# A change to a kernel

A Trainium2 kernel in Tile for eight cores. Each change is traced through the code before it is run; then its result is given, and at the end why.

## The inputs

From the reference program:

~~~python
kernel_name = 'mk_recurrent_d1_jaxref_r2_92911a'
~~~

The reference program's inputs, by name, type and shape, before any split over the cores:

~~~text
L0_attn_x: bfloat16 [4, 1024, 1024]
L0_attn_Wq: bfloat16 [1024, 1024]
L0_attn_Wk: bfloat16 [256, 1024]
L0_attn_Wv: bfloat16 [256, 1024]
L0_attn_Wo: bfloat16 [1024, 1024]
L0_ffn_in_gamma: bfloat16 [1024]
L0_ffn_in_beta: bfloat16 [1024]
L0_ffn_agg_w: bfloat16 [1024, 1024]
L0_ffn_agg_b: bfloat16 [1024]
L0_ffn_pn_gamma: bfloat16 [1024]
L0_ffn_pn_beta: bfloat16 [1024]
L0_ffn_d1_w: bfloat16 [1024, 4096]
L0_ffn_d1_b: bfloat16 [4096]
L0_ffn_d2_w: bfloat16 [4096, 1024]
L0_ffn_d2_b: bfloat16 [1024]
L0_ffn_bc_w: bfloat16 [1024, 1024]
L0_ffn_bc_b: bfloat16 [1024]
L0_ffn_gate_w: bfloat16 [1024, 1024]
L0_ffn_gate_b: bfloat16 [1024]
L0_ffn_out_gamma: bfloat16 [1024]
L0_ffn_out_beta: bfloat16 [1024]
~~~

## The kernel

This version passes the check below. Parts that the changes do not touch are left out, as marked.

~~~python
import numpy as np
import concourse.bass as bass
import concourse.tile as tile
from concourse import bass_isa, mybir
from concourse.masks import make_identity
from concourse.libnrt import (
    PhysicalAddress,
    get_dma_mask_from_physical,
    logical_to_physical_core_id,
)
F32 = mybir.dt.float32
BF16 = mybir.dt.bfloat16
AF = mybir.ActivationFunctionType
OP = mybir.AluOpType
AX = mybir.AxisListType
RED = bass_isa.ReduceOp
ENG = mybir.EngineType
# ... lines 18 to 27 left out
        "L0_ffn_agg_b": ("hbm",),
        "L0_ffn_d1_w": (None, ALL8),
        "L0_ffn_d1_b": (ALL8,),
        "L0_ffn_d2_w": (ALL8, None),
        "L0_ffn_bc_w": (None, "hbm"),
        "L0_ffn_bc_b": ("hbm",),
        "L0_ffn_gate_w": (None, "hbm"),
        "L0_ffn_gate_b": ("hbm",),
        "L0_ffn_out_gamma": ("hbm",),
        "L0_ffn_out_beta": ("hbm",),
    }
def route(arm, rank):
    lg = arm.logical
    dst = logical_to_physical_core_id(lg - lg % 8 + rank, arm.node_id_4, trn_type="TRN2")
    pa = PhysicalAddress.from_phys(dst)
    return pa, get_dma_mask_from_physical(arm.pa.phys, dst)
def bits(mask):
    return bin(mask).count("1")
def pick(mask, n):
    out, got = 0, 0
    for e in range(16):
        if mask >> e & 1 and got < n:
            out |= 1 << e
            got += 1
    return out
def kernel(tc, ins, outs):
    nc = tc.nc
    out = outs[0]
    i = {k.replace("L0_attn_", "").replace("L0_ffn_", ""): v for k, v in ins.items()}
    i = {k: v[:] for k, v in i.items()}
    x = i["x"]
    x = x.rearrange("b t c -> (b t) c")
    V, S, G, T, SP = nc.vector, nc.scalar, nc.gpsimd, nc.tensor, nc.sync
    eye = nc.inline_tensor(
        np.repeat(np.repeat(np.eye(4, dtype=np.float32), 2, axis=0)[:, None, :], 128, axis=1), name="eye4"
    )
    gat = nc.dram_tensor("gat", [4, 1024, 1024], BF16)
    from contextlib import ExitStack
    with ExitStack() as es:
# ... lines 67 to 87 stand in the diff
        xv = x.rearrange("(t p) c -> p t c", p=128)
        wq_n = const.tile([128, 4, 1024], BF16, name="wq_n", tag="natA")
        wk_n = const.tile([128, 1024], BF16, name="wk_n")
        wv_n = const.tile([128, 1024], BF16, name="wv_n")
        wo_n = const.tile([128, 4, 2, 512], BF16, name="wo_n")
        gw = const.tile([128, 8, 512], BF16, name="gw")
        aw = const.tile([128, 8, 512], BF16, name="aw", tag="natB")
        d1 = const.tile([128, 8, 512], BF16, name="d1", tag="d1")
        d2 = const.tile([128, 4, 1024], BF16, name="d2", tag="d2")
        bw = const.tile([128, 8, 512], BF16, name="bw")
        xh = const.tile([128, 8, 512], BF16, name="xh")
        kp = lambda w: w.rearrange("(k p) o -> p k o", p=128)
        gam = const.tile([128, 512], BF16, name="gam")
        bet = const.tile([128, 512], BF16, name="bet")
        rowv = lambda a: a.rearrange("(o f) -> o f", o=1)
        held = []
        def ld(o, in_):
            d = SP.dma_start(out=o, in_=in_)
            if held:
                tc.add_manual_dep(d.ins, held[0].ins.name, mybir.DependencyInfo(mybir.DependencyClass.Sync, mybir.DependencyReason.DATA), reason="keep the DMA queues short for the send")
            return d
        def load(o, in_, n):
            step = 8 // n
            for k in range(0, 8, step):
                ld(o[:, k : k + step], in_[:, k : k + step])
        def ld_x(t):
            ld(xt[:, t, :], xv[:, t, :])
        xr8 = const.tile([8, 128], BF16, name="xr8")
        ld(xr8[:], x[1023, :].rearrange("(k p) -> k p", p=128))
        load(aw[:], kp(i["agg_w"]), 4)
        ld_x(0)
        ld_x(1)
        ld(wk_n[:], i["Wk"])
        ld_x(2)
        ld_x(3)
        ld(wv_n[:], i["Wv"])
        wqv = i["Wq"].rearrange("(o p) c -> p o c", p=128)
        for o in range(4):
            ld(wq_n[:, o, :], wqv[:, o, :])
# ... lines 127 to 132 left out
        def loads3():
# ... lines 134 to 139 left out
            ld(gam[:], rowv(i["out_gamma"]).broadcast_to([128, 512]))
            ld(bet[:], rowv(i["out_beta"]).broadcast_to([128, 512]))
# ... lines 142 to 149 left out
        at = {}
# ... lines 151 to 170 left out
        def ps_s(shape, dt, name):
            return pp.tile(shape, dt, tag="S", bufs=2, name=name)
        def ps_acc(shape, dt, name):
            return pp.tile(shape, dt, tag="acc", bufs=2, name=name)
        def ps_mm(shape, dt, name):
            return pp.tile(shape, dt, tag="mm", bufs=1, name=name)
        alt = {"on": True, "k": 0}
        def ps_b(shape, dt, name):
            alt["k"] ^= 1
            if alt["k"] and (alt["on"] or not chain):
                return (ps_ch if not chain else ps_acc)(shape, dt, name)
            return ps_mm(shape, dt, name)
        def ps_ch(shape, dt, name):
            return pp.tile(shape, dt, tag="ch", bufs=1, name=name)
        prmT = const.tile([128, 48], F32, name="prmT")
        def params():
            ptp = ps_s([128, 48], BF16, "ptp")
# ... lines 188 to 190 left out
        perblk = lambda a, n: a.rearrange("p (k o) -> p k o", o=1).broadcast_to([128, a.shape[1], n])
# ... lines 192 to 201 left out
        def ln_tile(t):
            st = work.tile([128, 2, 6], F32, name="st")
            for k in range(2):
                bn = V.bn_stats(out=st[:, k, :], in_=xt[:, t, k * 512 : k * 512 + 512])
                tc.add_manual_dep(bn.ins, first_ops[0].ins.name, mybir.DependencyInfo(mybir.DependencyClass.NoSync, mybir.DependencyReason.DATA), reason="the chain's start goes first")
            V.bn_aggr(out=mr[:, t, :], in_=st[:])
# ... lines 208 to 210 left out
            V.tensor_scalar(out=xn_t[:], in0=xt[:, t, :], scalar1=mr[:, t, 0:1], scalar2=mr[:, t, 1:2], op0=OP.subtract, op1=OP.mult)
            ps = ps_s([128, 8, 128], BF16, "tps")
# ... lines 213 to 215 left out
        def w_tr(src, dst):
            ps = ps_s([128, 8, 128], BF16, "tps")
# ... lines 218 to 226 left out
        def chain_ln(t2, n, dst, eps, twice=False):
            V.tensor_tensor(out=t2[:, 1], in0=t2[:, 0], in1=t2[:, 0], op=OP.mult)
            ps = ps_ch([128, 16 * n], F32, "cps")
            T.matmul(ps[:], lhsT=inv_n[:], rhs=t2.rearrange("p a k b -> p (a k b)"), start=True, stop=True)
            sm = work.tile([128, 2, n], F32, name=f"sm_{n}")
            V.tensor_reduce(out=sm[:], in_=ps[:].rearrange("p (a k b) -> p a b k", a=2, k=8), axis=AX.X, op=OP.add)
            m2 = work.tile([128, n], F32, name=f"m2_{n}")
            V.tensor_tensor(out=m2[:], in0=sm[:, 0], in1=sm[:, 0], op=OP.mult)
            if twice:
                V.tensor_tensor(out=m2[:], in0=sm[:, 1], in1=m2[:], op=OP.subtract)
                V.tensor_scalar(out=m2[:], in0=m2[:], scalar1=1.0 + eps[1], scalar2=eps[0] * eps[1], op0=OP.mult, op1=OP.add)
# ... lines 238 to 240 left out
            V.tensor_tensor(out=dst, in0=t2[:, 0], in1=sm[:, 0].rearrange("p (o b) -> p o b", o=1).broadcast_to([128, 8, n]), op=OP.subtract)
            return m2
        chain = []
        def stage(gap, cost):
            return lambda f: chain.append((gap, cost, f))
        def stats_mm(t2, n):
            V.tensor_tensor(out=t2[:, 1], in0=t2[:, 0], in1=t2[:, 0], op=OP.mult)
            ps = ps_ch([128, 16 * n], F32, "cps")
            T.matmul(ps[:], lhsT=inv_n[:], rhs=t2.rearrange("p a k b -> p (a k b)"), start=True, stop=True)
            sm = work.tile([128, 2, n], F32, name=f"sm_{n}")
            V.tensor_reduce(out=sm[:], in_=ps[:].rearrange("p (a k b) -> p a b k", a=2, k=8), axis=AX.X, op=OP.add)
            m2 = work.tile([128, n], F32, name=f"m2_{n}")
            V.tensor_tensor(out=m2[:], in0=sm[:, 0], in1=sm[:, 0], op=OP.mult)
            return sm, m2
        bcol = lambda a, k: a.rearrange("p (o b) -> p o b", o=1).broadcast_to([128, k, a.shape[1]])
# ... lines 256 to 261 left out
        def _():
            xps = ps_ch([128, 8], BF16, "xps")
# ... lines 264 to 266 left out
        def _():
            sm, m2 = stats_mm(xl2[:], 1)
            V.tensor_tensor(out=m2[:], in0=sm[:, 1], in1=m2[:], op=OP.subtract)
            V.tensor_scalar(out=m2[:], in0=m2[:], scalar1=1.0 + 1e-6, scalar2=1e-11, op0=OP.mult, op1=OP.add)
# ... lines 271 to 273 left out
            V.scalar_tensor_tensor(out=xz[:], in0=xz[:], scalar=m2[:, 0:1], in1=perblk(P("in_gamma"), 1), op0=OP.mult, op1=OP.mult)
# ... lines 275 to 277 left out
        def _():
            aps = ps_ch([128, 4], F32, "aps")
# ... lines 280 to 285 left out
        def _():
            ats = ps_ch([4, 128], F32, "ats")
            T.transpose(ats[:], asb[:], identf[:])
            V.tensor_copy(out=atb[:], in_=ats[:])
            inc = cc.remote_dma_broadcast_einops(r_agg[:], atb[:], remote_sem=s_agg, repeat="R p f -> S p R f")
            held[:] = [cc.last_trigger]
            loads2()
            held[:] = []
            cc.wait_inc(s_agg, inc, acquire=[r_agg[:]])
# ... lines 295 to 297 left out
        def _():
            tps = ps_ch([128, 8, 4], F32, "thp")
# ... lines 300 to 305 left out
        def chain_step(step):
# ... lines 307 to 310 left out
            def _():
                sm, m2 = stats_mm(th2[:], 4)
                V.tensor_tensor(out=tz[:], in0=th, in1=bcol(sm[:, 0], 8), op=OP.subtract)
                V.tensor_tensor(out=tT[:], in0=tz[:], in1=perblk(P("pn_gamma"), 4), op=OP.mult)
# ... lines 315 to 318 left out
            if step == 0:
                @stage(0.3, 0.8)
                def _():
                    V.tensor_copy(out=pnb[:], in_=P("pn_beta"))
                    fps = ps_s([128, 4], F32, "fps")
# ... lines 324 to 329 left out
            def _():
                hps = ps_ch([128, 4, 4], F32, "hps")
# ... lines 332 to 335 left out
                V.tensor_tensor(out=hs[:], in0=hps[:], in1=bcol(rstd[0][:], 4), op=OP.mult)
# ... lines 337 to 341 left out
            def _():
                ops = ps_ch([128, 8, 4], F32, "ops")
# ... lines 344 to 348 left out
            def _():
                tp2 = ps_ch([32, 128], BF16, "tp2")
                T.transpose(tp2[:], o32[:], ident[:])
                V.tensor_copy(out=ob[:], in_=tp2[:])
                inc = cc.remote_dma_broadcast_einops(r_d2[step][:], ob[:], remote_sem=s_d2[step], repeat="R p f -> S p R f")
                if step == 0:
                    held[:] = [cc.last_trigger]
                    loads3()
                    held[:] = []
                cc.wait_inc(s_d2[step], inc, acquire=[r_d2[step][:]])
            @stage(4.3, 0.3)
            def _():
                rps = ps_ch([128, 8, 4], F32, "rps")
# ... lines 362 to 368 left out
        def _():
            tsel = const.tile([128, 8, 4], F32, name="tsel")
            V.tensor_tensor(out=tsel[:], in0=th, in1=sel[:].rearrange("p (o b) -> p o b", o=1).broadcast_to([128, 8, 4]), op=OP.mult)
            town = const.tile([128, 8], F32, name="town")
            V.tensor_reduce(out=town[:], in_=tsel[:], axis=AX.X, op=OP.add)
            trep = const.tile([128, 8, 128], BF16, name="trep")
            V.tensor_copy(out=trep[:], in_=perblk(town[:], 128))
            bps = ps_ch([128, 512], F32, "bps")
# ... lines 377 to 379 left out
            V.tensor_scalar(out=BCh[:], in0=bps[:], scalar1=0.5, scalar2=None, op0=OP.mult)
# ... lines 381 to 387 left out
        def parts(alloc, mms, done, cost):
            st = {}
            def unit(j):
                if j == 0:
                    st["ps"] = alloc()
                for f in mms[j : j + 3]:
                    f(st["ps"])
                if j + 3 >= len(mms):
                    done(st["ps"])
            return [(cost * min(3, len(mms) - j), lambda j=j: unit(j)) for j in range(0, len(mms), 3)]
        def proj_k(c):
            return parts(
                lambda: ps_b([128, 512], F32, "kps"),
                [lambda ps, k=k: T.matmul(ps[:], lhsT=wkT[:, k, :], rhs=xnT[:, k, c * 512 : c * 512 + 512], start=k == 0, stop=k == 7) for k in range(8)],
                lambda ps: S.copy(out=kT[:, c * 512 : c * 512 + 512], in_=ps[:]), 0.27)
        def proj_v(c):
            def mm(ps, t):
                for k in range(8):
                    T.matmul(ps[:, t], lhsT=xnT[:, k, (c * 4 + t) * 128 : (c * 4 + t) * 128 + 128], rhs=wvT[:, k, :], start=k == 0, stop=k == 7)
            def done(ps):
                S.copy(out=va[:, c * 4 : c * 4 + 4, :, 0:64], in_=ps[:])
                if c == 0:
                    G.tensor_copy(out=vs[0:4], in_=va[0:4, 0])
            return parts(lambda: ps_b([128, 4, 2, 64], F32, "vps"), [lambda ps, t=t: mm(ps, t) for t in range(4)], done, 0.5)
        def proj_q(c, o):
            return parts(
                lambda: ps_b([128, 512], F32, "qps"),
                [lambda ps, k=k: T.matmul(ps[:], lhsT=wqT[:, k, o, :, :].rearrange("p a d -> p (a d)"), rhs=xnT[:, k, c * 512 : c * 512 + 512], start=k == 0, stop=k == 7) for k in range(8)],
                lambda ps: (evac if c == 0 else S.copy)(qT[:, o, c * 512 : c * 512 + 512], ps[:]), 0.27)
        def wq_tr(ob):
            ps = ps_s([128, 8, 128], BF16, "tps")
            for k in range(8):
                T.transpose(ps[:, k, :], wq_n[:, ob, k * 128 : k * 128 + 128], ident[:])
            o0, half = (2 * ob) % 4, ob // 2
            evac(wqT[:, :, o0 : o0 + 2, half, :], ps[:].rearrange("p k (a d) -> p k a d", a=2))
        m_diag = const.tile([128, 128], BF16, name="m_diag")
        G.memset(m_diag[:], 1.0)
        G.affine_select(out=m_diag[:], in_=m_diag[:], pattern=[[1, 128]], compare_op=OP.is_ge, fill=0.0, base=0, channel_multiplier=-1)
# ... lines 426 to 441 stand in the diff
            groups = []
            for s in seg:
                for g in groups:
                    if sum(x[2] for x in g) + s[2] <= 4:
                        g.append(s)
                        break
                else:
                    groups.append([s])
# ... lines 450 to 456 stand in the diff
                n = sum(s[2] for s in grp) * 128
                sc = ps_s([128, 2, 512], F32, "sc")
                pos = 0
                for kb, t0, nt, sink in grp:
                    for e in range(2):
                        T.matmul(sc[:, e, pos : pos + nt * 128], lhsT=kT[e * 64 : e * 64 + 64, kb * 128 : kb * 128 + 128], rhs=qT[e * 64 : e * 64 + 64, o, t0 * 128 : (t0 + nt) * 128], start=True, stop=True)
                    pos += nt * 128
                pt = work.tile([128, 2, 512], BF16, name="pt", bufs=4)
                S.activation(out=pt[:, :, 0:n], in_=sc[:, :, 0:n], func=AF.Exp, scale=0.125)
                def masks():
                    if ("m", id(grp)) in st:
                        return
                    st["m", id(grp)] = True
                    dve(0.4)
                    pos = 0
                    for kb, t0, nt, sink in grp:
                        for t in range(t0, t0 + nt):
                            blk = pt[:, :, pos : pos + 128]
                            m = m_diag if t == kb else m_band0 if kb == 0 else m_band
                            if sink or kb < t < kb + 4:
                                pass
                            elif c >= 1:
                                V.tensor_tensor(out=blk, in0=blk, in1=m[:].rearrange("p (o f) -> p o f", o=1).broadcast_to([128, 2, 128]), op=OP.mult)
                            elif t == kb:
                                G.affine_select(out=blk, in_=blk, pattern=[[0, 2], [1, 128]], compare_op=OP.is_ge, fill=0.0, base=0, channel_multiplier=-1)
                            elif t == kb + 4 and kb == 0:
                                G.tensor_tensor(out=blk, in0=blk, in1=m_band0[:].rearrange("p (o f) -> p o f", o=1).broadcast_to([128, 2, 128]), op=OP.mult)
                            elif t == kb + 4:
                                G.affine_select(out=blk, in_=blk, pattern=[[0, 2], [-1, 128]], compare_op=OP.is_gt, fill=0.0, base=0, channel_multiplier=1)
                            pos += 128
                st["f", id(grp)] = masks
                if clock["man"]:
                    after(0.9, masks)
                else:
                    masks()
# ... lines 492 to 504 stand in the diff
                            T.matmul(acc[:, tt, e, :], lhsT=pt[:, e, pos : pos + 128], rhs=rhs, start=not st["begun"], stop=left[tt] == 0, skip_group_check=True)
                            st["begun"] = True
# ... lines 507 to 518 stand in the diff
                    norm()
            for gi, grp in enumerate(groups):
                n = sum(s[2] for s in grp)
                units.append((0.2 + n * 0.08, lambda grp=grp: scores(grp), 0.1 + n * 0.11, lambda grp=grp, last=gi == len(groups) - 1: values(grp, last)))
            return units
        slow = {}
        sl_m = const.tile([128, 512], F32, name="sl_m")
        sl_x = const.tile([128, 512], F32, name="sl_x")
        sl_b = const.tile([128, 128], F32, name="sl_b")
        def safe_rows(ps, c, t, e):
            if not slow:
                slow["s"] = const.tile([128, 6, 512], F32, name="sl_s", tag="d1")
                slow["p"] = const.tile([128, 6, 512], BF16, name="sl_p", tag="d2")
            sl_s, sl_p = slow["s"], slow["p"]
            kbs = list(range(max(0, t - 4), t + 1)) + ([0] if t >= 5 else [])
            n = len(kbs)
            hd = slice(e * 64, e * 64 + 64)
            low = -3.0e38
            for j, kb in enumerate(kbs):
                T.matmul(ps[:, j % 2, :], lhsT=kT[hd, kb * 128 : kb * 128 + 128], rhs=qT[hd, :, t * 128 : t * 128 + 128], start=True, stop=True)
                blk = sl_s[:, j, :].rearrange("p (o q) -> p o q", o=4)
                if kb == t - 4 == 0 and j == 0:
                    V.tensor_scalar(out=sl_b[:], in0=m_band0[:], scalar1=1.0, scalar2=-low, op0=OP.subtract, op1=OP.mult)
                    V.tensor_tensor(out=blk, in0=ps[:, j % 2, :].rearrange("p (o q) -> p o q", o=4), in1=sl_b[:].rearrange("p (o q) -> p o q", o=1).broadcast_to([128, 4, 128]), op=OP.add)
                    continue
                V.tensor_copy(out=sl_s[:, j, :], in_=ps[:, j % 2, :])
                if j == 5:
                    G.affine_select(out=blk, in_=blk, pattern=[[0, 4], [0, 128]], compare_op=OP.is_ge, fill=low, base=3, channel_multiplier=-1)
                elif kb == t:
                    G.affine_select(out=blk, in_=blk, pattern=[[0, 4], [1, 128]], compare_op=OP.is_ge, fill=low, base=0, channel_multiplier=-1)
                elif kb == t - 4:
                    G.affine_select(out=blk, in_=blk, pattern=[[0, 4], [-1, 128]], compare_op=OP.is_gt, fill=low, base=0, channel_multiplier=1)
            V.tensor_reduce(out=sl_m[:], in_=sl_s[:, 0:n, :].rearrange("p j f -> p f j"), axis=AX.X, op=OP.max)
            G.partition_all_reduce(sl_x[:], sl_m[:], 128, RED.max)
            V.tensor_tensor(out=sl_s[:, 0:n, :], in0=sl_s[:, 0:n, :], in1=sl_x[:].rearrange("p (j f) -> p j f", j=1).broadcast_to([128, n, 512]), op=OP.subtract)
            S.activation(out=sl_p[:, 0:n, :], in_=sl_s[:, 0:n, :], func=AF.Exp, scale=0.125)
            V.tensor_reduce(out=sl_m[:], in_=sl_p[:, 0:n, :].rearrange("p j f -> p f j"), axis=AX.X, op=OP.add)
            G.partition_all_reduce(sl_x[:], sl_m[:], 128, RED.add)
# ... lines 557 to 591 stand in the diff
                pa, mask = route(arm, (arm.logical % 8) ^ 1)
                cc.remote_dma(yo[c][:], yT[c][:], remote_sem=s_y[c], local_sem=sent_y, pid=pa.pnc, routing_id=pa.rid, dma_engine_mask=mask)
                if t is not None:
                    send_arm(arm, t)
            cc.wait_inc(s_y[c], 16, acquire=[yo[c][:]])
        uq = const.tile([128, 2, 8, 512], BF16, name="uq", tag="xt")
        u, xq = uq[:, 0], uq[:, 1]
        st2 = const.tile([128, 8, 2], F32, name="st2")
        sg = u
        def gate(t):
            def done(ps):
                S.activation(out=sg[:, t, :], in_=ps[:], func=AF.Tanh, scale=0.5)
                def vec():
                    dve(0.53)
                    V.tensor_scalar(out=sg[:, t, :], in0=sg[:, t, :], scalar1=1.0, scalar2=None, op0=OP.add)
                    V.tensor_scalar(out=xq[:, t, :], in0=xh[:, t, :], scalar1=mr[:, t, 0:1], scalar2=mr[:, t, 1:2], op0=OP.subtract, op1=OP.mult)
                    clock["gates"] += 1
                if clock["man"]:
                    after(0.8, vec)
                else:
                    vec()
            mms = [lambda ps: T.matmul(ps[:], lhsT=ones_b[:], rhs=gb[:], start=True, stop=False)]
            mms += [lambda ps, k=k: T.matmul(ps[:], lhsT=xnT[:, k, t * 128 : t * 128 + 128], rhs=gw[:, k, :], start=False, stop=k == 7) for k in range(8)]
            return parts(lambda: ps_b([128, 512], F32, "gps"), mms, done, 0.27)
        pair = lambda a: a.rearrange("p (o f) -> p o f", o=1).broadcast_to([128, 2, 512])
        def u_a(t):
            ut = u[:, t : t + 2, :]
            V.tensor_tensor(out=ut, in0=ut, in1=pair(BCh[:]), op=OP.mult)
            V.tensor_tensor(out=ut, in0=ut, in1=xq[:, t : t + 2, :], op=OP.add)
        def u_b(t):
            st = work.tile([128, 6], F32, name="st6")
            V.bn_stats(out=st[:], in_=u[:, t, :])
            V.bn_aggr(out=st2[:, t, :], in_=st[:])
        def stats(c):
            s2 = slice(4 * c, 4 * c + 4)
            for arm in tc.SwitchCoreId([ENG.Pool]):
                pa, mask = route(arm, (arm.logical % 8) ^ 1)
                cc.remote_dma(r_st[c][:], st2[:, s2, :], remote_sem=s_st[c], pid=pa.pnc, routing_id=pa.rid, dma_engine_mask=mask)
        def stats_in(c):
            s2 = slice(4 * c, 4 * c + 4)
            cc.wait_inc(s_st[c], 16, acquire=[r_st[c][:]], expected_ns=5000)
            own, oth = st2[:, s2, :], r_st[c]
            V.tensor_tensor(out=mu[:, s2], in0=own[:, :, 0], in1=oth[:, :, 0], op=OP.add)
            V.tensor_scalar(out=mu[:, s2], in0=mu[:, s2], scalar1=-0.5, scalar2=None, op0=OP.mult)
            V.tensor_tensor(out=df[:, s2], in0=own[:, :, 0], in1=oth[:, :, 0], op=OP.subtract)
            V.tensor_tensor(out=df[:, s2], in0=df[:, s2], in1=df[:, s2], op=OP.mult)
            V.tensor_tensor(out=rs[:, s2], in0=own[:, :, 1], in1=oth[:, :, 1], op=OP.add)
            V.tensor_scalar(out=rs[:, s2], in0=rs[:, s2], scalar1=0.5, scalar2=1e-6, op0=OP.mult, op1=OP.add)
            V.scalar_tensor_tensor(out=rs[:, s2], in0=df[:, s2], scalar=0.25, in1=rs[:, s2], op0=OP.mult, op1=OP.add)
            G.tensor_tensor(out=rs[:, s2], in0=rs[:, s2], in1=nh[:, 0:4], op=OP.pow)
            G.tensor_tensor(out=mu[:, s2], in0=mu[:, s2], in1=rs[:, s2], op=OP.mult)
        mu = const.tile([128, 8], F32, name="mu")
        rs = const.tile([128, 8], F32, name="rs")
        df = const.tile([128, 8], F32, name="df")
        g_tz = {}
        def g_a(t):
            for tt in (t, t + 1):
                V.tensor_scalar(out=u[:, tt, :], in0=u[:, tt, :], scalar1=rs[:, tt : tt + 1], scalar2=mu[:, tt : tt + 1], op0=OP.mult, op1=OP.add)
            ut = u[:, t : t + 2, :]
            V.tensor_tensor(out=ut, in0=ut, in1=pair(gam[:]), op=OP.mult)
        def g_b(t):
            ut = u[:, t : t + 2, :]
            V.tensor_tensor(out=ut, in0=ut, in1=pair(bet[:]), op=OP.add)
            def act():
                g_tz[t] = work.tile([128, 2, 512], BF16, name="tz", bufs=2)
                S.activation(out=g_tz[t][:], in_=ut, func=AF.Tanh)
                slack.insert(0, (clock["t"] + 1.4, 0.94, lambda: g_c(t)))
            after(clock["dv"] - clock["t"] + 0.15, act)
        def g_c(t):
            g_done.add(t)
            ut = u[:, t : t + 2, :]
            V.tensor_scalar(out=g_tz[t][:], in0=g_tz[t][:], scalar1=1.0, scalar2=None, op0=OP.add)
            V.tensor_tensor(out=ut, in0=g_tz[t][:], in1=ut, op=OP.mult)
        osb = const.tile([128, 8, 512], BF16, name="outsb", tag="natB")
        wo_p = const.tile([128, 4, 2, 4, 2, 64], BF16, name="wo_p", tag="natA")
        def wo_copy(ob):
            G.tensor_copy(out=wo_p[:, ob], in_=wo_n[:, ob].rearrange("p s (a o d) -> p s o a d", a=2, d=64))
        def wo_tr(ob):
            ps = ps_b([128, 2, 4, 128], BF16, "wops")
            for s in range(2):
                for o in range(4):
# ... lines 673 to 686 stand in the diff
                lambda ps, s=s, o=o: T.matmul(ps[:], lhsT=(yT if s == 0 else yo)[c][:, o, tt * 128 : tt * 128 + 128], rhs=woT[:, s, o, :], start=s == 0 and o == 0, stop=s == 1 and o == 3)
                for s in range(2) for o in range(4)
            ]
            return parts(alloc, mms, done, 0.27)
        def send_arm(arm, t):
            rows = slice(t * 128, t * 128 + 128)
            src = osb[:, t, :]
            dst = lambda ap, b, h: ap[b, rows, h * 512 : h * 512 + 512]
            r = arm.logical % 8
            if r:
                pa, mask = route(arm, 0)
                cc.remote_dma(dst(gat, r // 2, r % 2), src, remote_sem=s_out[t], local_sem=sent_out, pid=pa.pnc, routing_id=pa.rid, dma_engine_mask=pick(mask, 8))
            else:
                SP.dma_start(out=dst(out, 0, 0), in_=src)
                cc.wait_inc(s_out[t], 56, acquire=[gat[:, rows, :]])
                SP.dma_start(out=dst(out, 0, 1), in_=dst(gat, 0, 1))
                SP.dma_start(out=out[1:4, rows, :], in_=gat[1:4, rows, :])
            if t == 7:
                cc.wait_inc(sent_y, 16 * NC, acquire_for_writing=[a[:] for a in yT], block_collective=True)
                if r:
                    cc.wait_inc(sent_out, 8 * 8, acquire_for_writing=[osb[:]], block_collective=True)
        def send_out(t):
            for arm in tc.SwitchCoreId([ENG.Pool, ENG.SP]):
                send_arm(arm, t)
        COST = {}
        clock = {"t": 0.0, "chain": 0.0, "bc": False, "n": 0, "gates": 0, "u": 0, "dv": 0.0, "man": False}
        pend, later, g_done = [], [], set()
        slack = []
        def dve(cost):
            clock["dv"] = max(clock["dv"], clock["t"]) + cost
        def fill():
            while clock["dv"] <= clock["t"] + 0.2:
                k = next((k for k, q in enumerate(slack) if q[0] <= clock["t"]), None)
                if k is None:
                    return
                _, cost, f = slack.pop(k)
                dve(cost)
                f()
# ... lines 725 to 741 left out
        def after(dt, f):
            at_ = clock["t"] + dt
            k = len(later)
            while k and later[k - 1][0] > at_:
                k -= 1
            later.insert(k, (at_, f))
        def step_chain(most=99):
            while chain and most and clock["chain"] + chain[0][0] <= clock["t"] + 0.35:
                most -= 1
                gap, cost, f = chain.pop(0)
                f()
                clock["t"] += cost
                clock["chain"] = clock["t"]
        manual = ExitStack()
        def run(cost, f, *a):
            step_chain()
            if clock["bc"] and not clock["man"]:
                clock["man"] = True
                manual.enter_context(tc.manual_schedule(engines={ENG.DVE, ENG.Activation}))
            while clock["bc"] and 2 * clock["u"] + 2 <= clock["gates"]:
                push_u(clock["u"])
                clock["u"] += 1
            for q in (later, pend):
                while q and q[0][0] <= clock["t"]:
                    q.pop(0)[1]()
            if clock["man"]:
                fill()
            f(*a)
            clock["t"] += COST.get(clock["n"], cost)
            clock["n"] += 1
        def flush():
            while pend:
                pend.pop(0)[1]()
        def halve():
            V.tensor_scalar(out=gam[:], in0=gam[:], scalar1=0.5, scalar2=None, op0=OP.mult)
            V.tensor_scalar(out=bet[:], in0=bet[:], scalar1=0.5, scalar2=None, op0=OP.mult)
        marked = set()
        def mix(c, work_, carry=(), hold=True, pad=0.0):
            seq, late = [], list(carry)
            for cs, fs, cv, fv in A(c):
                seq.append((cs, fs))
                late.append((cv, fv))
                if len(late) > 2:
                    seq.append(late.pop(0))
# ... lines 786 to 792 stand in the diff
                seq, late = seq + late, []
            total, work_total = sum(q[0] for q in seq), pad + sum(w[0] for ws in work_ for w in ws)
            state = {"done": 0.0}
            def attend():
                q = seq.pop(0)
                run(*q)
                state["done"] += q[0]
            spent = 0.0
            for ws in work_:
                for j, w in enumerate(ws):
                    if w[1] in (y_tr, check_all) and w[2] not in marked:
                        while w[2] not in marked:
                            attend()
                        for _ in range(2):
                            attend()
                    run(*w)
                    spent += w[0]
                    ahead = 0.2 if j == len(ws) - 1 else -0.3
                    while seq and state["done"] < total * spent / work_total + ahead:
                        attend()
            while seq:
                attend()
            return late
        A = lambda c: [u_ for o in range(4) for u_ in attention(c, o)] + []
        wtr = lambda w_n, dst: (0.9, w_tr, lambda k: w_n[:, k * 128 : k * 128 + 128], dst[:])
        def runs(units):
            for w in units:
                run(*w)
        flat = lambda ls: [w for l in ls for w in l]
        with tc.manual_schedule(engines={ENG.PE}):
            for _ in range(4):
                clock["t"] = clock["chain"] + chain[0][0]
                step_chain(1)
            run(1.0, ln_tile, 0)
            run(1.0, ln_tile, 1)
            run(*wtr(wk_n, wkT))
            run(1.0, ln_tile, 2)
            run(1.0, ln_tile, 3)
            run(*wtr(wv_n, wvT))
            runs(proj_k(0))
            runs(proj_v(0))
            for ob in range(4):
                run(0.7, wq_tr, ob)
            for o in range(4):
                runs(proj_q(0, o))
            alt["on"] = False
            first = [[(0.7, ln_tile, t)] for t in range(4, 8)] + [proj_k(1), proj_v(1)]
            q1 = [proj_q(1, o) for o in range(4)]
            gates = [gate(t) for t in range(8)]
            outs_ = [out_proj(t) for t in range(8)]
            one = lambda c, f, *a: [(c, f) + a]
            wt = [one(0.8, wo_tr, ob) for ob in range(4)]
            run(0.0, halve)
            held_ = mix(0, first + gates[0:1])
# ... lines 847 to 874 stand in the diff
~~~

## The check

Each version is built for the chip and then run in the instruction-level simulator with its race detector on. The run must end, and the outputs must be finite and agree with the reference within bounds. A version can fail by a data race, a semaphore race, a deadlock, NaN or inf, wrong values, a read of memory that it has not written, or a refusal by the build. The simulator fills memory that was never written with NaN and refuses most reads of bytes that still belong to an earlier tile. Tile gives a tile its slot at its first write; tiles of one tag take their slots in the order in which the code first writes them, while other ready work may be reordered; a deadlock over slots is found when the kernel is built.

## Change 1, to the kernel above

~~~diff
--- before.py
+++ after.py
@@ -67,21 +67,23 @@
         pool = lambda name, bufs=1: es.enter_context(tc.sbuf_pool(name=name, bufs=bufs))
         const, work = pool("const"), pool("work", 2)
         pp = es.enter_context(tc.psum_pool(name="ps", bufs=1))
-        NC = 4
+        CH = [(0, 1), (2, 3), (4, 5), (6,), (7,)]
+        NC = len(CH)
+        chunk = {t: c for c, ts in enumerate(CH) for t in ts}
         r_agg = const.tile([4, 8, 128], BF16, name="r_agg")
         r_d2 = [const.tile([32, 8, 128], BF16, name=f"r_d2_{k}") for k in range(4)]
-        yo = [const.tile([128, 4, 256], BF16, name=f"yo{c}") for c in range(NC)]
+        yo = [const.tile([128, 4, 128 * len(CH[c])], BF16, name=f"yo{c}") for c in range(NC)]
         r_st = [const.tile([128, 4, 2], F32, name=f"r_st{c}") for c in range(2)]
         cc = es.enter_context(
             tc.collective(
                 replica_groups=GROUPS,
                 shared_outs=[r_agg[:]] + [r[:] for r in r_d2] + [t[:] for t in yo] + [t[:] for t in r_st] + [gat[:]],
-                sems=5 + 2 * NC + 8 + 2,
+                sems=17 + NC,
             )
         )
-        s_agg, s_d2, s_st = cc.sems[0], cc.sems[1:5], cc.sems[5 : 5 + NC]
-        s_y, s_out = cc.sems[5 + NC : 5 + 2 * NC], cc.sems[5 + 2 * NC : 13 + 2 * NC]
-        sent_y, sent_out = cc.sems[13 + 2 * NC], cc.sems[14 + 2 * NC]
+        s_agg, s_d2, s_st = cc.sems[0], cc.sems[1:5], cc.sems[5:7]
+        s_y, s_out = cc.sems[9 : 9 + NC], cc.sems[9 + NC : 17 + NC]
+        sent_y, sent_out = cc.sems[7], cc.sems[8]
         pid = SP.partition_id()
         h = pid & 1
         xt = const.tile([128, 8, 1024], BF16, name="xt", tag="xt")
@@ -426,16 +428,15 @@
         m_band = const.tile([128, 128], BF16, name="m_band")
         G.memset(m_band[:], 1.0)
         G.affine_select(out=m_band[:], in_=m_band[:], pattern=[[-1, 128]], compare_op=OP.is_gt, fill=0.0, base=0, channel_multiplier=1)
-        yn = [const.tile([128, 2, 4, 128], BF16, name=f"yn{c}") for c in range(NC)]
-        yT = [const.tile([128, 4, 256], BF16, name=f"yT{c}") for c in range(NC)]
+        yn = [const.tile([128, len(CH[c]), 4, 128], BF16, name=f"yn{c}") for c in range(NC)]
+        yT = [const.tile([128, 4, 128 * len(CH[c])], BF16, name=f"yT{c}") for c in range(NC)]
         rl = const.tile([128, NC, 4, 4], F32, name="rl")
         def segments(c):
-            t0 = 2 * c
             seg = []
-            for kb in range(max(0, t0 - 4), t0 + 2):
-                qs = [t for t in (t0, t0 + 1) if kb <= t <= kb + 4]
+            for kb in range(max(0, CH[c][0] - 4), CH[c][-1] + 1):
+                qs = [t for t in CH[c] if kb <= t <= kb + 4]
                 seg.append((kb, qs[0], len(qs), False))
-            qs = [t for t in (t0, t0 + 1) if t >= 5]
+            qs = [t for t in CH[c] if t >= 5]
             if qs:
                 seg.append((0, qs[0], len(qs), True))
             seg.sort(key=lambda s: -s[2])
@@ -450,7 +451,7 @@
             return groups
         def attention(c, o):
             groups = segments(c)
-            left = [sum(1 for g in groups for s in g if s[1] <= t < s[1] + s[2]) for t in (2 * c, 2 * c + 1)]
+            left = [sum(1 for g in groups for s in g if s[1] <= t < s[1] + s[2]) for t in CH[c]]
             st = {"begun": False}
             units = []
             def scores(grp):
@@ -492,13 +493,13 @@
                 st[id(grp)] = pt
             def values(grp, last):
                 if not st["begun"]:
-                    st["acc"] = ps_acc([128, 2, 2, 65], F32, "acc")
+                    st["acc"] = ps_acc([128, len(CH[c]), 2, 65], F32, "acc")
                 acc, pt = st["acc"], st[id(grp)]
                 st["f", id(grp)]()
                 pos = 0
                 for kb, t0, nt, sink in grp:
                     for t in range(t0, t0 + nt):
-                        tt = t - 2 * c
+                        tt = t - CH[c][0]
                         left[tt] -= 1
                         for e in range(2):
                             rhs = vs[:, e, :] if sink else va[:, kb, e, :]
@@ -507,12 +508,13 @@
                         pos += 128
                 def norm():
                     dve(0.43)
-                    r = rl[:, c, o, :].rearrange("p (t e) -> p t e", t=2)
+                    nt = len(CH[c])
+                    r = rl[:, c, o, 0 : 2 * nt].rearrange("p (t e) -> p t e", t=nt)
                     V.reciprocal(out=r, in_=acc[:, :, :, 64])
                     V.tensor_tensor(
                         out=yn[c][:, :, o, :].rearrange("p t (e d) -> p t e d", e=2),
                         in0=acc[:, :, :, 0:64],
-                        in1=r.rearrange("p t (e x) -> p t e x", x=1).broadcast_to([128, 2, 2, 64]), op=OP.mult)
+                        in1=r.rearrange("p t (e x) -> p t e x", x=1).broadcast_to([128, nt, 2, 64]), op=OP.mult)
                 if last and clock["man"] and o < 3:
                     after(0.3, norm)
                 elif last:
@@ -557,35 +559,36 @@
             V.reciprocal(out=sl_x[:], in_=sl_x[:])
             for j, kb in enumerate(kbs):
                 T.matmul(ps[hd, 0, :], lhsT=va[:, kb, e, 0:64], rhs=sl_p[:, j, :], start=j == 0, stop=j == n - 1)
-            V.tensor_tensor(out=yT[c][hd, :, (t - 2 * c) * 128 : (t - 2 * c) * 128 + 128], in0=ps[hd, 0, :].rearrange("p (o q) -> p o q", o=4), in1=sl_x[hd, :].rearrange("p (o q) -> p o q", o=4), op=OP.mult)
-        okt = const.tile([128, 2, 64], F32, name="okt")
-        okm = const.tile([128, 4], F32, name="okm")
-        unsafe = const.tile([1, 4], mybir.dt.int32, name="unsafe")
+            V.tensor_tensor(out=yT[c][hd, :, (t - CH[c][0]) * 128 : (t - CH[c][0]) * 128 + 128], in0=ps[hd, 0, :].rearrange("p (o q) -> p o q", o=4), in1=sl_x[hd, :].rearrange("p (o q) -> p o q", o=4), op=OP.mult)
+        okt = const.tile([128, 2, 4, 4], F32, name="okt")
+        okm = const.tile([128, NC], F32, name="okm")
+        unsafe = const.tile([1, NC], mybir.dt.int32, name="unsafe")
         flags = {}
-        def check_rows(c0, c1):
-            n = (c1 - c0) * 16
-            r = rl[:, c0:c1].rearrange("p c o k -> p (c o k)")
-            V.tensor_scalar(out=okt[:, 0, 0:n], in0=r, scalar1=1e20, scalar2=None, op0=OP.is_le)
-            V.scalar_tensor_tensor(out=okt[:, 1, 0:n], in0=r, scalar=1e-30, in1=okt[:, 0, 0:n], op0=OP.is_ge, op1=OP.mult)
-            V.tensor_reduce(out=okm[:, c0 : c0 + 1], in_=okt[:, 1, 0:n], axis=AX.X, op=OP.min)
+        def check_rows(c):
+            n = 2 * len(CH[c])
+            r = rl[:, c, :, 0:n]
+            ok = okt[:, :, :, 0:n]
+            V.tensor_scalar(out=ok[:, 0], in0=r, scalar1=1e20, scalar2=None, op0=OP.is_le)
+            V.scalar_tensor_tensor(out=ok[:, 1], in0=r, scalar=1e-30, in1=ok[:, 0], op0=OP.is_ge, op1=OP.mult)
+            V.tensor_reduce(out=okm[:, c : c + 1], in_=ok[:, 1], axis=AX.XY, op=OP.min)
         def check_all(c0):
             ps = ps_ch([1, 1], F32, "okps")
             T.matmul(ps[:], lhsT=okm[:, c0 : c0 + 1], rhs=inv_n[:, 0:1], start=True, stop=True)
             V.tensor_scalar(out=unsafe[:, c0 : c0 + 1], in0=ps[:], scalar1=0.1249, scalar2=None, op0=OP.is_lt)
-        def guard(c0, c1):
-            bad = nc.values_load(unsafe[0:1, c0 : c0 + 1], engines=[ENG.PE, ENG.Activation, ENG.DVE, ENG.Pool], min_val=0, max_val=1)
+        def guard(c):
+            bad = nc.values_load(unsafe[0:1, c : c + 1], engines=[ENG.PE, ENG.Activation, ENG.DVE, ENG.Pool], min_val=0, max_val=1)
             with tc.If(bad > 0):
                 ps = ps_s([128, 2, 512], F32, "slps")
-                for c in range(c0, c1):
-                    for t in (2 * c, 2 * c + 1):
-                        for e in range(2):
-                            safe_rows(ps, c, t, e)
+                for t in CH[c]:
+                    for e in range(2):
+                        safe_rows(ps, c, t, e)
         def y_tr(c):
-            ps = ps_s([128, 4, 2, 128], BF16, "yps")
+            nt = len(CH[c])
+            ps = ps_s([128, 4, nt, 128], BF16, "yps")
             for o in range(4):
-                for t in range(2):
+                for t in range(nt):
                     T.transpose(ps[:, o, t, :], yn[c][:, t, o, :], ident[:])
-            dve(0.6)
+            dve(0.3 * nt)
             V.tensor_copy(out=yT[c][:], in_=ps[:].rearrange("p o t q -> p o (t q)"))
         def y_send(c, t=None):
             for arm in tc.SwitchCoreId([ENG.Pool] if t is None else [ENG.Pool, ENG.SP]):
@@ -673,14 +676,15 @@
                     T.transpose(ps[:, s, o, :], wo_p[:, ob, s, o, :, :].rearrange("p a d -> p (a d)"), ident[:])
             S.copy(out=woT[:, :, :, ob * 128 : ob * 128 + 128], in_=ps[:])
         def out_proj(t):
-            c, tt = t // 2, t % 2
+            c = chunk[t]
+            tt = t - CH[c][0]
             def done(ps):
                 dve(0.94)
                 V.tensor_tensor(out=u[:, t, :], in0=ps[:], in1=u[:, t, :], op=OP.mult)
                 V.tensor_tensor(out=osb[:, t, :], in0=u[:, t, :], in1=xh[:, t, :], op=OP.add)
                 pend.append((clock["t"] + 2.5, lambda: send_out(t)))
             def alloc():
-                while t - tt not in g_done:
+                while t - t % 2 not in g_done:
                     (slack or later).pop(0)[-1]()
                 return ps_b([128, 512], F32, "sps")
             mms = [
@@ -786,7 +790,7 @@
             cv, fv = late[-1]
             def last():
                 fv()
-                check_rows(c, c + 1)
+                check_rows(c)
                 marked.add(c)
             late[-1] = (cv, last)
             if not hold:
@@ -847,28 +851,23 @@
             for ob in range(4):
                 run(0.0, wo_copy, ob)
             with tc.manual_schedule(engines={ENG.Pool}):
-                send = lambda c: [one(0.0, flush), one(0.5, guard, c, c + 1), one(0.0, y_send, c)]
+                send = lambda c: [one(0.0, flush), one(0.5, guard, c), one(0.0, y_send, c)]
                 held_ = mix(1, gates[1:2] + [one(0.6, y_tr, 0)] + gates[2:3] + [one(0.1, check_all, 0)] + gates[3:4] + send(0) + gates[4:8] + [wt[0], q1[0], wt[1], q1[1], wt[2], q1[2], wt[3]], held_)
                 while chain:
                     clock["t"] = max(clock["t"], clock["chain"] + chain[0][0])
                     step_chain()
                 held_ = mix(2, [one(0.1, check_all, 1), one(0.6, y_tr, 1), outs_[0], q1[3]] + send(1) + [outs_[1], outs_[2]], held_)
-                mix(3, [one(0.1, check_all, 2), one(0.6, y_tr, 2), outs_[3]] + send(2) + [outs_[4]], held_, False, 1.5)
-                run(*outs_[5][0])
-                run(*outs_[5][1])
-                run(0.1, check_all, 3)
-                run(0.6, y_tr, 3)
+                held_ = mix(3, [one(0.1, check_all, 2), one(0.6, y_tr, 2), outs_[3]] + send(2) + [outs_[4]], held_)
+                mix(4, [one(0.1, check_all, 3), one(0.4, y_tr, 3)] + send(3) + [outs_[5]], held_, False, 0.5)
+                run(*outs_[6][0])
+                run(*outs_[6][1])
+                run(0.1, check_all, 4)
+                run(0.4, y_tr, 4)
                 run(0.0, flush)
-                run(*outs_[5][2])
-                run(0.5, guard, 3, 4)
-                run(0.0, y_send, 3)
+                run(*outs_[6][2])
+                run(0.5, guard, 4)
+                run(0.0, y_send, 4)
                 flush()
-                tail = outs_[6] + outs_[7]
-                run(*tail[0])
-                run(*tail[3])
-                run(*tail[1])
-                run(*tail[2])
-                run(*tail[4])
-                run(*tail[5])
+                runs(outs_[7])
                 flush()
                 manual.close()
~~~

### Trace

1. Hunks in order.
 - Setup: `CH = [(0, 1), (2, 3), (4, 5), (6,), (7,)]`, `NC = 5`, map `chunk`, `yo` sized `128 * len(CH[c])`, `sems=17 + NC`, new semaphore slices.
 - `yn`, `yT`, `rl` sized by chunk; `segments` walks `CH[c]`.
 - `left`, the `acc` shape, `tt`, and `norm` with `nt`.
 - `safe_rows` offset, `okt`, `okm`, `unsafe`, `check_rows(c)` with `AX.XY`, `guard(c)`, `y_tr` with `nt`.
 - `out_proj` maps through `chunk`; its `alloc` test becomes `t - t % 2`.
 - `mix` calls `check_rows(c)`.
 - The driver gains `mix(4, ...)` and a new tail.

2. Semaphores. 17 + 5 = 22. `s_agg` is 0, `s_d2` 1..4, `s_st` 5..6, `sent_y` 7, `sent_out` 8, `s_y = [9:14]`, `s_out = [14:22]`. There is no overlap and the last index is 21. `s_st` shrinks to two, matching `r_st ... for c in range(2)` and `st2` slices of four tiles. `sent_y` is awaited at `16 * NC` = 80; `y_send` runs for chunks 0 to 4, five sends of 16. One shared counter across DMAs in flight is unsafe only at partial counts; 80 is the full total, so it can be met only after all five.

3. Bytes. `yo`, `yT` and `yn` each hold 3·2048 + 2·1024 = 8192 bytes per partition, the same as 4·2048. `rl` grows by 64 bytes, `okt` falls from 512 to 128. Space is not a concern.

4. Segments. Chunk 0: kb 0 has two tiles, kb 1 one. Chunk 2 (4,5): kb 0 one tile, kb 1..4 two, kb 5 one, sink for t=5: total 11, groups 4, 4, 3. Chunk 3: kb 2..6 one each plus a sink: six, groups 4 and 2. Chunk 4: kb 3..7 plus a sink, likewise 4 and 2. No `qs` is empty when `qs[0]` is read. `left` for t=7 is 6, and reaches 0 at the sixth block.

5. `acc` of [128, 1, 2, 65] is 520 bytes, in one bank. Only the first matmul has `start`. Could e=1 accumulate onto old data? The Trainium skill (PSUM) says the first-flag clears the bits of the whole 2 KiB bank on the written quadrants, so e=1 finds clear bits and overwrites.

6. `norm` for nt=1: `rl[:, c, o, 0:2]` becomes [128,1,2], matching `acc[:, :, :, 64]`; the broadcast is [128,1,2,64], matching `yn[c]`. Columns 2..3 of `rl` for chunks 3 and 4 are never written. Are they read? `check_rows` takes `rl[:, c, :, 0:n]` with n=2, so no. `okt[..., 0:2]` is written before its reduce. `AX.XY` over [128,4,n] gives one value per partition into `okm[:, c : c + 1]`, all eight or sixteen flags covered. It is a free-axis VectorE reduce, which is legal for that engine.

7. Delayed norms. For o<3 in manual mode, `after(0.3, norm)` defers. Does `check_rows` or `y_tr` get emitted ahead of o=2's norm? The last group for chunks 3 and 4 has n=2, cost 0.1 + 0.22 = 0.32 > 0.3, so the next `run` pops it from `later` before its own `f`. The o=3 norm is immediate. `last` calls `fv()` and then `check_rows`. So all `rl` and `yn` writes precede their reads.

8. `mix(4)` order. The carry is the two last values of chunk 3, h0 and h1. Sequence: s0, h0, s1, h1 (marks 3), s2, v0, s3, v1, ... `check_all, 3` attends until marked, then two more, to cumulative 2.80 of 7.82; `seq` has 18 entries, so `pop(0)` never meets an empty list. `hold=False` drains the rest, and chunk 4 is marked before `run(0.1, check_all, 4)`.

9. PSUM tag "acc", two slots. Could `outs_[5]` hold a slot that a later accumulator needs before the projection closes on the manual PE order? Work total is 0.1+0.4+0.5+2.16+0.5 = 3.66. After the first projection unit the target is 7.82·1.81/3.66 − 0.3 = 3.57: s3, v1, s4. After the second, 5.30: v2 (opens o=1), s5, v3, s6. The third unit then closes the projection, before v4 opens o=2. Worst rotation: o0 slot 0, projection slot 1, o1 slot 0 (o0's norm is emitted), o2 slot 1 after the close. No cycle.

10. `mix(3)` similarly: total 7.07 over work 5.52. `outs_[3]` opens at 2.91 done; its first two targets, 1.63 and 2.67, bring no attention. `outs_[4]` opens at 4.65 done; s5, v3 follow, then s6, v4 opening o=2 on the slot of o=1, whose norm came out before. The projection then closes. `pt` has 4 buffers and at most three groups are outstanding.

11. Producers for `out_proj`. `outs_[0]`,`[1]` use chunk 0, sent in mix 1. `outs_[2]` follows `send(1)`; `[3]` too. `[4]` follows `send(2)`, `[5]` uses chunk 2. `[6]` uses chunk 3, transposed and sent in mix 4. `[7]` follows `y_send, 4`. `t - t % 2` gives 4 for 5 and 6 for 6 and 7, the keys that `g_c` adds; the body of `push_u` is left out.

12. Tail. `outs_[6][0..1]` hold one bank while `check_all` uses "ch" and `y_tr` uses "S" with nt=1, 1 KiB. `flush` emits pending sends; `outs_[6][2]` queues `send_out(6)`, flushed after `y_send, 4`. `send_out(7)` is last and holds the `sent_y` wait, after all five sends.

13. Cross-core cycle? Rank 0 waits for 56 on `s_out[t]`; other ranks' output t depends on chunk sends, stats sends and the chain's broadcasts, which every rank emits before it. `send(c)` flushes first on every rank alike. No core waits for a send placed after its own wait.

14. `guard(c)` reads `unsafe[0:1, c : c + 1]`, written by `check_all` of the same c in every mix and the tail. `safe_rows` writes `yT[c]` at `(t - CH[c][0]) * 128`, offset 0 for chunks 3 and 4, inside 128 columns.

15. Weighing. No fault was found. The riskiest new accesses are the half-filled `rl` rows, closed by `rl[:, c, :, 0:n]`, and the slot order around `outs_[5]` in `mix(4)`, closed by the count in step 9. Left-out scheduling code keeps some doubt about slots. The forecast is that the version passes.

Verdict before the run: it passes the check (chance of passing: 83 in 100).

### Result

The version deadlocked.

~~~text
concourse.bass_interp.DeadlockException: Deadlock detected!
Tile okps_9951 (needed by I-9952, InstMatmult from kernel.py::576) is waiting for a slot of tag 'ch' of pool 'ps' (bufs=1); all of that tag's slots are held by sps_9944.
If the tiles on a line above must be live at the same time, raise bufs= for their tag or give some of them another tag.
Core 0, ins I-9953, InstTensorScalarPtr from kernel.py::577 deadlocked waiting for instruction I-9952, InstMatmult from kernel.py::576 to complete in instruction I-9953
Core 0, ins I-9955, InstMatmult from kernel.py::590 deadlocked waiting for instruction I-9952, InstMatmult from kernel.py::576 to start in instruction I-9955
Core 0, ins I-9956, InstMatmult from kernel.py::590 deadlocked waiting for instruction I-9955, InstMatmult from kernel.py::590 to start in instruction I-9956
Core 0, ins I-9957, InstMatmult from kernel.py::590 deadlocked waiting for instruction I-9956, InstMatmult from kernel.py::590 to start in instruction I-9957
Core 0, ins I-9959, InstTensorCopy from kernel.py::592 deadlocked waiting for instruction I-9955, InstMatmult from kernel.py::590 to complete in instruction I-9959
Core 0, ins I-9959, InstTensorCopy from kernel.py::592 deadlocked waiting for instruction I-9957, InstMatmult f
~~~

## Trying a fix

The message names `okps` of `check_all` (the matmul at line 576) waiting for tag `ch`, which has one slot, held by an `sps` tile of `out_proj`. `ps_b` flips `alt["k"]` at each call and, once `chain` is empty, gives odd calls `ch` and even calls `mm`. Before `outs_[0]` stand 23 calls: 6 in the first projections, 2 in `first`, 8 gates, 4 `wo_tr`, 3 of `q1`. So `outs_[0]` is call 24, `q1[3]` 25, `outs_[5]` 30 on `mm`, `outs_[6]` 31 on `ch`. The change's tail holds `outs_[6]` open, where `outs_[5]` stood before. Its evacuation follows `outs_[6][2]`, which the manual PE order puts behind `check_all`: a cycle. No projection may span a check. Every mix from `mix(1)` on already runs its check between whole parts; moving the tail's check first does likewise, whatever the parity.

~~~diff
--- before.py
+++ after.py
@@ -860,7 +860,7 @@
                 held_ = mix(3, [one(0.1, check_all, 2), one(0.6, y_tr, 2), outs_[3]] + send(2) + [outs_[4]], held_)
                 mix(4, [one(0.1, check_all, 3), one(0.4, y_tr, 3)] + send(3) + [outs_[5]], held_, False, 0.5)
+                run(0.1, check_all, 4)
                 run(*outs_[6][0])
                 run(*outs_[6][1])
-                run(0.1, check_all, 4)
                 run(0.4, y_tr, 4)
                 run(0.0, flush)
~~~

`mix(4)` drains with `hold=False`, so `check_rows(4)` is already emitted and `okm` is written. `okps` then takes `ch` after the `okps` of `check_all, 3` and is released by its own `tensor_scalar`; `outs_[6]` takes it next. `y_tr` uses tag `S` and stays between the projection's units. No tile or count is added. The remaining risk is a later fault hidden by this stop, in the final sends or in left-out scheduling lines, so passing is likely. Chance of passing: 86 in 100.

The patched version passed the check.

The run confirms that closing the wait on `ch` is enough: no second deadlock, race or wrong value showed in the simulator, though the patched version was not run on a chip. The patch cures the fault. It gives up two units of `outs_[6]` that stood ahead of the last check on the tensor engine; `y_tr` keeps its place between units. Giving `outs_[6]` the `mm` slot would be another repair; it was not tried. "No projection may span a check" is stricter than this kernel needs: a projection that holds `mm` may span one. The count of 23 calls also assumes that no left-out line calls `ps_b`; the message, which names an `sps` tile as the holder of `ch`, agrees with it.

## Why change 1 failed

With one slot under a tag, in a fixed PE order, no other tile of that tag may be first written on PE between the first and last matmul of a group that holds the slot; tiles of other tags may, if a slot of their own tag is free by then. The rule comes from `bufs=1` in `ps_ch`, `manual_schedule` and the message. The old tail also ran `check_all, 3` inside a projection, but `outs_[5]` was an even call, so its tile lay in "mm" and "ch" was free.

On a chip. The build stops while the instructions are being ordered, so no program exists and nothing reaches a chip.

The trace in hindsight. Step 12 reached the spot and passed over it: "`outs_[6][0..1]` hold one bank while `check_all` uses "ch"". It took the held bank for another one and never followed `alt["k"] ^= 1` through the calls.

Steps 9 and 10 chased the wrong tag. They placed the projections in the two-slot "acc" rotation, but `while chain` has emptied `chain` before `mix(2, ...)`, so from there `ps_b` returns "ch" or "mm" and never "acc". Step 15 then took the slot question as closed by step 9, which had looked only at `outs_[5]`.

Moving the split from `outs_[5]` to `outs_[6]` flipped the parity, which a comparison of the two tails would have exposed. The patched version leaves the split there and moves only the check in front of it.

To carry over. When a change moves a half-finished matmul group to another index and its allocator alternates between single-slot tags, count the calls to learn which tag it holds, then check every tile requested in the fixed PE order before the group closes.
